# A change to a kernel

A Trainium2 kernel in raw Bass. Each change is traced through the code before it is run; then its result is given, and at the end why.

## The inputs

The reference program's inputs, by name, type and shape:

~~~text
x: float32 [32, 64, 256]
cond_1024: float32 [32, 256]
mask_BxS_ik0: int32 [32, 64]
L0_cond_norm_w: float32 [256]
L0_cond_scale_w: float32 [256, 256]
L0_cond_scale_b: float32 [256]
L0_cond_shift_w: float32 [256, 256]
L0_cond_shift_b: float32 [256]
L0_cond_qkv_w: float32 [768, 256]
L0_cond_proj_w: float32 [256, 256]
L0_cond_proj_b: float32 [256]
L0_cond_mlp_w1: float32 [2048, 256]
L0_cond_mlp_b1: float32 [2048]
L0_cond_mlp_w2: float32 [256, 1024]
L0_cond_mlp_b2: float32 [256]
~~~

## The kernel

This version passes the check below. Parts that the changes do not touch are left out, as marked.

~~~python
from contextlib import ExitStack
import concourse.bass as bass
from concourse import mybir
F32 = mybir.dt.float32
F32R = mybir.dt.float32r
I32 = mybir.dt.int32
ALU = mybir.AluOpType
ACT = mybir.ActivationFunctionType
AX_X = mybir.AxisListType.X
P = 128
BATCH, SEQ, C = 32, 64, 256
HEADS = 16
D = C // HEADS
F = 4 * C
TILES = 4
GTOK = TILES * P
GROUPS = BATCH * SEQ // GTOK
BT = P // SEQ
BG = TILES * BT
NT = GROUPS * TILES
CK = C // P
HC = HEADS // CK
FJ = F // P
PAIRS = HEADS // 2
ROWS = 4
R = P // ROWS
SCALE = float(D) ** -0.5
EPS = 1e-6
MASKED = -1.0e30
DOWN_LAG = 3
WCH = 1024
QK_AT, V_AT = 0, CK * 2 * C
W1_AT = V_AT + CK * C
W2_AT = W1_AT + CK * 2 * F
W_COLS = W2_AT + FJ * C
W_STARTS = (0, WCH, *range(W1_AT, W_COLS, WCH))
W_ENDS = W_STARTS[1:] + (W_COLS,)
W_CHUNKS = len(W_STARTS)
W_LO_DVE = (7,)
SCALE_B, SHIFT_B, NORM_W, MLP_B1 = 0, CK, 2 * CK, 3 * CK
VEC_COLS = 3 * CK + 2 * FJ
def block_kernel(nc, x, cond_t, mask, weights, proj_w, mod_w, vecs, rows, out):
    x_v = x.rearrange("(g t p) c -> g p t c", g=GROUPS, t=TILES)
    out_v = out.rearrange("(n p) c -> n p c", p=P)
    with ExitStack() as ctx:
        def sb(name, shape, dt=F32):
            return ctx.enter_context(nc.sbuf_tensor(name, shape, dt))
        def ps(name, shape):
            return ctx.enter_context(nc.psum_tensor(name, shape, F32))
        def sem(name):
            return ctx.enter_context(nc.semaphore(name))
        w_hi = sb("w_hi", [P, W_COLS], F32R)
        w_lo = sb("w_lo", [P, W_COLS], F32R)
        w_raw = sb("w_raw", [P, 2, WCH])
        w_pr = sb("w_pr", [P, CK, C])
        vec = sb("vec", [P, VEC_COLS])
# ... lines 57 to 81 left out
        x_inv = sb("x_inv", [P, TILES])
        x1 = sb("x1", [P, TILES, C])
        x1_nrm = sb("x1_nrm", [P, TILES, C])
        x1_ssq = sb("x1_ssq", [P, TILES])
        x1_pow = sb("x1_pow", [P, TILES])
        x1_inv = sb("x1_inv", [P, TILES])
        y = sb("y", [P, TILES, C])
        h_full = sb("h_full", [P, CK, GTOK])
        h1_hi = sb("h1_hi", [P, CK, GTOK], F32R)
        h1_lo = sb("h1_lo", [P, CK, GTOK], F32R)
        h2_hi = sb("h2_hi", [P, CK, GTOK], F32R)
        h2_lo = sb("h2_lo", [P, CK, GTOK], F32R)
        q_eo = sb("q_eo", [P, CK, BG, 2, SEQ])
        k_t = sb("k_t", [P, CK, GTOK])
        s_max = sb("s_max", [P, ROWS, BT * CK])
        m_hl = sb("m_hl", [P, ROWS, R], F32R)
        m_t = sb("m_t", [P, P], F32R)
        p_t = sb("p_t", [P, 2, ROWS, CK, 2, SEQ])
        v_m = sb("v_m", [P, TILES, PAIRS, 4, D])
        ones_m = sb("ones_m", [P, 4, D])
        sum_inv = sb("sum_inv", [P, BT, CK, SEQ])
        o_t = sb("o_t", [P, CK, P])
        gate = sb("gate", [P, 2, GTOK])
        half_b1 = sb("half_b1", [P, FJ])
        g_hi = sb("g_hi", [P, FJ, GTOK], F32R)
        g_lo = sb("g_lo", [P, FJ, GTOK], F32R)
        gate_tanh = w_raw[:, :, 0:GTOK]
        cond_tanh = y[:, 0, 0:CK * BATCH].rearrange("p (k b) -> p k b", k=CK)
        table_warm = y[:, 1, 0:1]
        mod_sb = p_t[:, 1].rearrange("p r c h q -> p (r c h q)").rearrange("p (s k n) -> p s k n", s=2, k=CK)
        ps_a = ps("ps_a", [P, ROWS, 512])
        ps_c = ps("ps_c", [P, 2, 512])
        ps_m = ps("ps_m", [P, 2, 512])
        wqk = [w[:, QK_AT:V_AT].rearrange("p (k n) -> p k n", k=CK) for w in (w_hi, w_lo)]
        wv = [w[:, V_AT:W1_AT].rearrange("p (k n) -> p k n", k=CK) for w in (w_hi, w_lo)]
        w1 = [w[:, W1_AT:W2_AT].rearrange("p (k n) -> p k n", k=CK) for w in (w_hi, w_lo)]
        w2 = [w[:, W2_AT:W_COLS].rearrange("p (j n) -> p j n", j=FJ) for w in (w_hi, w_lo)]
        h1, h2, g_t = (h1_hi, h1_lo), (h2_hi, h2_lo), (g_hi, g_lo)
        ps_o = ps_c[:, :, 0:P].rearrange("p b (c q) -> p b c q", c=CK)
        ps_sum = ps_c[:, :, P:2 * P].rearrange("p b (c q) -> p b c q", c=CK)
        ps_proj = ps_c[:, 0, 2 * P:2 * P + C]
        ps_max = ps_a[:, 0, 2 * P:3 * P]
        PARTS = ((0, 0), (0, 1), (1, 0))
        vec_loaded, rows_loaded, cond_loaded = sem("vec_loaded"), sem("rows_loaded"), sem("cond_loaded")
        mask_loaded, mod_loaded = sem("mask_loaded"), sem("mod_loaded")
        w_loaded = [sem("w_loaded_even"), sem("w_loaded_odd")]
        w_hi_done = sem("w_hi_done")
        w_lo_dve, w_lo_pool = sem("w_lo_dve"), sem("w_lo_pool")
        ident_ready, consts_ready = sem("ident_ready"), sem("consts_ready")
        consts_built, mask_step, mod_step = sem("consts_built"), sem("mask_step"), sem("mod_step")
        exp_tab_done, exp_tab_ready = sem("exp_tab_done"), sem("exp_tab_ready")
        cond_silu, mod_done, heads_ready = sem("cond_silu"), sem("mod_done"), sem("heads_ready")
        zeroed = sem("zeroed")
# ... lines 135 to 142 left out
        st_done, exp_done = sem("st_done"), sem("exp_done")
        v_done, v_copied = sem("v_done"), sem("v_copied")
        pv_done = sem("pv_done")
        sum_inverted, o_done = sem("sum_inverted"), sem("o_done")
# ... lines 147 to 158 left out
        block = ctx.enter_context(nc.Block())
        is0 = lambda g: isinstance(g, int) and g == 0
        def wait_w_lo(eng, s):
            if s in W_LO_DVE:
                eng.wait_ge(w_lo_dve, W_LO_DVE.index(s) + 1)
            else:
                eng.wait_ge(w_lo_pool, s + 1 - sum(v <= s for v in W_LO_DVE))
        last_banks = [ps_a[:, 2, 0:C], ps_a[:, 3, 0:C], ps_c[:, 0, 0:C], ps_c[:, 1, 0:C]]
        def v_bank(g, t):
            return (ps_m[:, t // 2] if is0(g) else ps_a[:, 2 + t // 2])[:, (t % 2) * C:(t % 2 + 1) * C]
        def k_bank(g, c):
            return ps_m[:, c, :] if g == 1 else ps_a[:, 2 + c, :]
        def row_tile(r):
            return slice(r * R, (r + 1) * R)
        @block.sync
        def _(sp):
            def load_x(g):
                if not is0(g):
                    sp.wait_ge(x_normed, TILES * g)
                    sp.wait_ge(x_biased, TILES * g)
                src = x_v[g] if isinstance(g, int) else x_v[bass.ds(g, 1)].rearrange("a p t c -> (a p) t c")
                sp.dma_start(x_in[:], src).then_inc(x_loaded, 16)
            def load_w(s):
                if s >= 2:
                    wait_w_lo(sp, s - 2)
                at, end = W_STARTS[s], W_ENDS[s]
                sp.dma_start(w_raw[:, s % 2, 0:end - at], weights[:, at:end]).then_inc(w_loaded[s % 2], 16)
            load_x(0)
            sp.dma_start(vec[:], vecs).then_inc(vec_loaded, 16)
# ... lines 188 to 196 left out
            load_x(1)
            for s in range(4, W_CHUNKS):
                load_w(s)
            def store_y(g):
                for t in range(TILES):
                    n = TILES * g + t
                    sp.wait_ge(ps_m_read, n + 2)
                    dst = out_v[n] if isinstance(n, int) else out_v[bass.ds(n, 1)].rearrange("a p c -> (a p) c")
                    sp.dma_start(dst, y[:, t, :]).then_inc(y_free, 16)
            for g in range(1, GROUPS - 1):
# ... lines 207 to 212 left out
        def _(pe):
            def product(dst, lhs, rhs, lhs_at, rhs_at, n):
                for k in range(n):
                    for a, b in PARTS:
                        last = pe.matmul(dst, lhs[a][:, k, lhs_at], rhs[b][:, k, rhs_at],
                                         start=(k == 0 and (a, b) == PARTS[0]),
                                         stop=(k == n - 1 and (a, b) == PARTS[-1]))
                return last
            def keep_warm(n, bank=ps_c):
                for _ in range(n):
                    pe.matmul(bank[:, 1, 3 * P:4 * P], ident[:], ident[:], start=True, stop=True)
            def modulation():
                pe.wait_ge(cond_silu, 1)
                pe.wait_ge(mod_loaded, 16)
                for s in range(2):
                    for m in range(CK):
                        for k in range(CK):
                            last = pe.matmul(ps_m[:, s, m * BATCH:(m + 1) * BATCH],
                                             mod_sb[:, s, k, m * P:(m + 1) * P], cond[:, k, :],
                                             start=(k == 0), stop=(k == CK - 1))
                    last.then_inc(mod_done, 1)
            def exp_table():
                pe.wait_ge(mask_step, 5)
                for b in range(BT):
                    rows_ = slice(b * SEQ, (b + 1) * SEQ)
                    mine = ident[0:BATCH, 0:BATCH].rearrange("s (n b) -> s b n", b=BT)[:, b, :]
                    pe.matmul(ps_c[rows_, 0, 0:NT], mask_bias[0:BATCH, :], mine, start=True, stop=True)
                    last = pe.matmul(ps_c[rows_, 0, NT:2 * NT], seq_scale[0:BATCH, :].broadcast_to([BATCH, SEQ]), mine,
                                     start=True, stop=True)
                last.then_inc(exp_tab_done, 1)
            def x_transposed(g, bank=ps_a):
                if bank is ps_m:
                    pe.wait_ge(v_copied, TILES)
                elif not is0(g):
                    pe.wait_ge(exp_done, TILES * g)
                for t in range(TILES):
                    pe.wait_ge(x_normed, TILES * g + t + 1)
                    for c in range(CK):
                        last = pe.transpose(bank[:, c, t * P:(t + 1) * P], x_nrm[:, t, c * P:(c + 1) * P], ident[:])
                        if t == TILES - 1:
                            last.then_inc(xt_done, 1)
            def k_proj(g, chunks=range(CK)):
                pe.wait_ge(h1_lo_done, CK * g + CK)
                if g == 1:
                    pe.wait_ge(h1_scaled, 2 * CK)
                for c in chunks:
                    product(k_bank(g, c), wqk, h1, slice(C + c * P, C + (c + 1) * P), slice(0, GTOK), CK)\
                        .then_inc(k_done, 1)
            def q_proj(g):
                pe.wait_ge(h1_scaled, CK * g + CK)
                if g == 1:
                    pe.wait_ge(exp_done, TILES)
                for c in range(CK):
                    product(ps_a[:, c, :], wqk, h1, slice(c * P, (c + 1) * P), slice(0, GTOK), CK).then_inc(q_done, 1)
            def v_proj(g, tiles):
                for t in tiles:
                    if is0(g):
                        pe.wait_ge(ps_m_read, 1)
                    else:
                        pe.wait_ge(k_copied, CK * g + t // 2 + 1)
                    product(v_bank(g, t), h1, wv, slice(t * P, (t + 1) * P), slice(0, C), CK).then_inc(v_done, 1)
            def scores(g, t):
                n = TILES * g + t
                if t == 0:
                    pe.wait_ge(q_copied, 2 * CK * (g + 1))
                    pe.wait_ge(k_copied, CK * (g + 1))
                    if not is0(g):
                        pe.wait_ge(v_copied, TILES * (g + 1))
                else:
                    pe.wait_ge(exp_done, n)
                for b in range(BT):
                    for r in range(ROWS):
                        s = r * R + BT * n + b
                        pe.matmul(ps_a[:, r, b * P:(b + 1) * P], ident_r[row_tile(r), s:s + 1].broadcast_to([R, P]),
                                  mask_row[row_tile(r), :].unsqueeze(1).broadcast_to([R, CK, SEQ]),
                                  start=(b == 0), stop=False)
                for c in range(CK):
                    for b in range(BT):
                        for r in range(ROWS):
                            at = slice(t * P + b * SEQ, t * P + (b + 1) * SEQ)
                            last = pe.matmul(ps_a[:, r, b * P + c * SEQ:b * P + (c + 1) * SEQ],
                                             q_eo[row_tile(r), c, BT * t + b].rearrange("p h q -> p (h q)"),
                                             k_t[row_tile(r), c, at], start=False,
                                             stop=(c == CK - 1 and b == BT - 1))
                last.then_inc(s_done, 1)
            def max_transposed(g, t):
                pe.wait_ge(max_split, TILES * g + t + 1)
                pe.transpose(ps_max, m_hl[:].bitcast(F32).rearrange("p r i -> p (r i)"), ident[:]).then_inc(maxt_done, 1)
            def scores_t(g, t):
                pe.wait_ge(maxt_copied, TILES * g + t + 1)
                for c in range(CK):
                    for r in range(ROWS):
                        pe.matmul(ps_a[:, r, 2 * P + c * P:2 * P + (c + 1) * P],
                                  sel[row_tile(r), c].rearrange("p b k -> p (b k)"), m_t[row_tile(r), :],
                                  start=(c == 0), stop=False)
                for c in range(CK):
                    for b in range(BT):
                        for r in range(ROWS):
                            at = slice(t * P + b * SEQ, t * P + (b + 1) * SEQ)
                            last = pe.matmul(ps_a[b * SEQ:(b + 1) * SEQ, r, 2 * P + c * P:2 * P + (c + 1) * P],
                                             k_t[row_tile(r), c, at],
                                             q_eo[row_tile(r), c, BT * t + b].rearrange("p h q -> p (h q)"),
                                             start=False, stop=(c == CK - 1))
                last.then_inc(st_done, 1)
            def p_times_v(g, t):
                n = TILES * g + t
                pe.wait_ge(exp_done, n + 1)
                if is0(n):
                    pe.wait_ge(exp_tab_ready, 1)
                    pe.wait_ge(v_copied, TILES)
                elif t == 0:
                    pe.wait_ge(h2_scaled, CK * g)
                else:
                    pe.wait_ge(o_done, n)
                    pe.wait_ge(x1_done, n)
                for hp in range(2):
                    for r in range(ROWS):
                        for b in range(BT):
                            seq = slice(b * SEQ, (b + 1) * SEQ)
                            pe.matmul(ps_c[row_tile(r), b, P:2 * P],
                                      ones_m[seq, 2 * hp:2 * hp + 2, :].rearrange("p h d -> p (h d)"),
                                      p_t[seq, n % 2, r, :, hp, :], start=(hp == 0), stop=(hp == 1))
                for c in range(CK):
                    for hp in range(2):
                        for r in range(ROWS):
                            for b in range(BT):
                                seq = slice(b * SEQ, (b + 1) * SEQ)
                                last = pe.matmul(ps_c[row_tile(r), b, c * SEQ:(c + 1) * SEQ],
                                                 v_m[seq, t, c * ROWS + r, 2 * hp:2 * hp + 2, :]
                                                 .rearrange("p h d -> p (h d)"),
                                                 p_t[seq, n % 2, r, c, hp, :], start=(hp == 0), stop=(hp == 1))
                last.then_inc(pv_done, 1)
            def projection(g, t):
                n = TILES * g + t
                pe.wait_ge(o_done, n + 1)
                if is0(n):
                    pe.wait_ge(pr_loaded, 16)
                for k in range(CK):
                    last = pe.matmul(ps_proj, o_t[:, k, :], w_pr[:, k, :], start=(k == 0), stop=(k == CK - 1))
                last.then_inc(proj_done, 1)
            def x1_transposed(g):
                pe.wait_ge(x1_normed, TILES * g + TILES)
                pe.wait_ge(x1_done, TILES * g + TILES)
                for c in range(CK):
                    for t in range(TILES):
                        last = pe.transpose(ps_c[:, c, t * P:(t + 1) * P], x1_nrm[:, t, c * P:(c + 1) * P], ident[:])
                    last.then_inc(x1t_done, 1)
            def mlp_gate(m, j, bank=ps_m, ahead=0):
                n = FJ * m + j
                if j == 0:
                    pe.wait_ge(h2_lo_done, CK * m + CK)
                if j <= ahead and bank is ps_m:
                    pe.wait_ge(ps_m_read, TILES * m + 1)
                elif j > ahead:
                    pe.wait_ge(gate_read, n - ahead)
                product(bank[:, 0, :], w1, h2, slice(j * P, (j + 1) * P), slice(0, GTOK), CK).then_inc(gate_done, 1)
            def mlp_up(m, j, bank=ps_m, ahead=0):
                n = FJ * m + j
                if j > ahead:
                    pe.wait_ge(up_read, n - ahead)
                product(bank[:, 1, :], w1, h2, slice(F + j * P, F + (j + 1) * P), slice(0, GTOK), CK)\
                    .then_inc(up_done, 1)
            def mlp_down(m, t, js=range(FJ)):
                n = TILES * m + t
                if js[0] == 0:
                    if t == 0:
                        pe.wait_ge(gate_read, FJ * m + FJ)
                    elif t == 1:
                        pe.wait_ge(up_read, FJ * m + FJ)
                    else:
                        pe.wait_ge(ps_m_read, n)
                for j in js:
                    if t == 0:
                        wait_g(m, j)
                    last = down_chunk(m, t, j, ps_m[:, t % 2, 0:C])
                if js[-1] == FJ - 1:
                    last.then_inc(down_done, 1)
            def wait_g(m, j):
                pe.wait_ge((g_lo_even, g_lo_odd)[j % 2], FJ // 2 * m + j // 2 + 1)
            def down_chunk(m, t, j, dst):
                for a, b in PARTS:
                    last = pe.matmul(dst, g_t[a][:, j, t * P:(t + 1) * P], w2[b][:, j, :],
                                     start=(j == 0 and (a, b) == PARTS[0]), stop=(j == FJ - 1 and (a, b) == PARTS[-1]))
                return last
            def last_mlp(m):
                for step in range(FJ + DOWN_LAG):
                    if step < FJ:
                        mlp_gate(m, step, (ps_a, ps_m)[step % 2], 1)
                        mlp_up(m, step, (ps_a, ps_m)[step % 2], 1)
                    j = step - DOWN_LAG
                    if j >= 0:
                        wait_g(m, j)
                        for t in range(TILES):
                            last = down_chunk(m, t, j, last_banks[t])
                            if j == FJ - 1:
                                last.then_inc(down_done, 1)
            def early(more):
                return 2 if more else 6
            def stage_x(g, m, more):
                for t in range(TILES):
                    mlp_gate(m, 2 * t)
                    max_transposed(g, t)
                    mlp_up(m, 2 * t)
                    scores_t(g, t)
                    if t > 0:
                        projection(g, t - 1)
                    mlp_gate(m, 2 * t + 1)
                    mlp_up(m, 2 * t + 1)
                    if t + 1 < TILES:
                        scores(g, t + 1)
                    elif more:
                        x_transposed(g + 1)
                    p_times_v(g, t)
            def first_group():
                scores(0, 0)
                exp_table()
                for t in range(TILES):
                    max_transposed(0, t)
                    if t == 2:
                        x_transposed(1, ps_m)
                    if t == 3:
                        k_proj(1, (0,))
                    scores_t(0, t)
                    if t > 0:
                        projection(0, t - 1)
                    if t == 3:
                        k_proj(1, (1,))
                    if t + 1 < TILES:
                        scores(0, t + 1)
                    p_times_v(0, t)
                q_proj(1)
                v_proj(1, range(TILES))
                projection(0, TILES - 1)
                scores(1, 0)
                x1_transposed(0)
            def stage_y(g, m, more):
                mlp_down(m, 0)
                projection(g, TILES - 1)
                if more:
                    mlp_down(m, 1)
                    k_proj(g + 1)
                    q_proj(g + 1)
                    x1_transposed(g)
                    mlp_down(m, 2)
                    v_proj(g + 1, range(TILES))
                    mlp_down(m, 3)
                    scores(g + 1, 0)
                else:
                    mlp_down(m, 1)
                    x1_transposed(g)
                    mlp_down(m, 2)
                    mlp_down(m, 3)
            pe.wait_ge(ident_ready, 2)
            keep_warm(10)
            modulation()
            x_transposed(0)
            keep_warm(12)
            wait_w_lo(pe, 0)
            k_proj(0)
            q_proj(0)
            wait_w_lo(pe, 1)
            v_proj(0, range(TILES))
            pe.wait_ge(consts_built, 4)
            pe.wait_ge(mask_step, 3)
            first_group()
            wait_w_lo(pe, W_CHUNKS - 1)
            wait_w_lo(pe, W_CHUNKS - 2)
            for g in range(1, GROUPS - 1):
                stage_x(g, g - 1, True)
                stage_y(g, g - 1, True)
            last = GROUPS - 1
            stage_x(last, last - 1, False)
            stage_y(last, last - 1, False)
            last_mlp(last)
        @block.scalar
        def _(act):
            act.dma_start(cond[:], cond_t).then_inc(cond_loaded, 16)
            act.dma_start(mod_sb, mod_w).then_inc(mod_loaded, 16)
            act.wait_ge(consts_ready, 1)
            act.activation(table_warm[:], neg_half[:, 0:1], ACT.Exp)
            act.wait_ge(cond_loaded, 16)
            act.activation(cond_tanh[:], cond[:], ACT.Tanh, scale=0.5).then_inc(cond_tanh_done, 1)
            def w_split_hi(s):
                act.wait_ge(w_loaded[s % 2], 16 * (s // 2 + 1))
                at, end = W_STARTS[s], W_ENDS[s]
                act.activation(w_hi[:, at:end], w_raw[:, s % 2, 0:end - at], ACT.Copy).then_inc(w_hi_done, 1)
            def x_squares(g):
                act.wait_ge(x_loaded, 16 * g + 16)
                if not is0(g):
                    act.wait_ge(xt_done, CK * g)
                    act.wait_ge(x_inverted, g)
                for t in range(TILES):
                    act.activation(x_nrm[:, t, :], x_in[:, t, :], ACT.Square, scale=1.0 / 16.0,
                                   accum_out=x_ssq[:, t:t + 1]).then_inc(x_squared, 1)
            def x_norms(g, tiles=range(TILES)):
                act.wait_ge(x_inverted, g + 1)
                act.wait_ge(x_squared, TILES * g + TILES)
                for t in tiles:
                    act.activation(x_nrm[:, t, :], x_in[:, t, :], ACT.Copy, scale=x_inv[:, t:t + 1])\
                        .then_inc(x_normed, 1)
            def h1_parts(g):
                if not is0(g):
                    act.wait_ge(v_done, TILES * g)
                for c in range(CK):
                    act.wait_ge(h1_full, CK * g + c + 1)
                    act.activation(h1_hi[:, c, :], h_full[:, c, :], ACT.Copy).then_inc(h1_hi_done, 1)
            def h2_parts(g):
                if not is0(g):
                    act.wait_ge(up_done, FJ * g)
                for c in range(CK):
                    act.wait_ge(h2_full, CK * g + c + 1)
                    act.activation(h2_hi[:, c, :], h_full[:, c, :], ACT.Copy).then_inc(h2_hi_done, 1)
            def k_copy(g):
                for c in range(CK):
                    act.wait_ge(k_done, CK * g + c + 1)
                    act.activation(k_t[:, c, :], k_bank(g, c), ACT.Copy).then_inc(k_copied, 1)
            def q_copy(g):
                if is0(g):
                    act.wait_ge(heads_ready, 2)
                for c in range(CK):
                    act.wait_ge(q_done, CK * g + c + 1)
                    for e in range(2):
                        act.activation(q_eo[:, c, :, e, :], ps_a[:, c, :].rearrange("p (s q) -> p s q", q=SEQ), ACT.Copy,
                                       scale=head_eo[:, e:e + 1]).then_inc(q_copied, 1)
            def v_copy(g):
                if is0(g):
                    act.wait_ge(zeroed, 2)
                for t in range(TILES):
                    act.wait_ge(v_done, TILES * g + t // 2 * 2 + 2)
                    if not is0(g):
                        act.wait_ge(pv_done, TILES * (g - 1) + t + 1)
                    act.activation(v_m[:, t, :, 0:4:3, :], v_bank(g, t).rearrange("p (j h d) -> p j h d", j=PAIRS, h=2),
                                   ACT.Copy).then_inc(v_copied, 1)
            def max_copy(g, t):
                act.wait_ge(maxt_done, TILES * g + t + 1)
                act.activation(m_t[:], ps_max, ACT.Copy).then_inc(maxt_copied, 1)
            def exps(g, t):
                n = TILES * g + t
                act.wait_ge(st_done, n + 1)
                if is0(n):
                    act.wait_ge(exp_tab_ready, 1)
                elif n >= 2:
                    act.wait_ge(pv_done, n - 1)
                act.activation(p_t[:, n % 2].rearrange("p r c h q -> p r (c h q)"), ps_a[:, :, 2 * P:4 * P], ACT.Exp,
                               bias=exp_tab[:, 0, n:n + 1], scale=exp_tab[:, 1, n:n + 1]).then_inc(exp_done, 1)
            def x1_squares(g, t):
                n = TILES * g + t
                act.wait_ge(x1_done, n + 1)
                if not is0(g):
                    act.wait_ge(x1t_done, CK * g)
                act.activation(x1_nrm[:, t, :], x1[:, t, :], ACT.Square, scale=1.0 / 16.0,
                               accum_out=x1_ssq[:, t:t + 1]).then_inc(x1_squared, 1)
            def x1_norm(g, t):
                act.wait_ge(x1_inverted, TILES * g + t + 1)
                act.wait_ge(x1_squared, TILES * g + t + 1)
                act.activation(x1_nrm[:, t, :], x1[:, t, :], ACT.Copy, scale=x1_inv[:, t:t + 1])\
                    .then_inc(x1_normed, 1)
            def gate_parts(m, j, bank=ps_m):
                n = FJ * m + j
                act.wait_ge(gate_done, n + 1)
                if j >= 2:
                    act.wait_ge((g_lo_even, g_lo_odd)[j % 2], FJ // 2 * m + j // 2)
                act.activation(gate_tanh[:, j % 2, :], bank[:, 0, :], ACT.Tanh, bias=half_b1[:, j:j + 1], scale=0.5)
                act.activation(gate[:, j % 2, :], bank[:, 0, :], ACT.Identity, bias=half_b1[:, j:j + 1], scale=0.5)\
                    .then_inc(gate_read, 1)
            def g_first(m, j):
                n = FJ * m + j
                act.wait_ge(g_done, n + 1)
                act.activation(g_hi[:, j, :], gate[:, j % 2, :], ACT.Copy).then_inc(g_hi_done, 1)
            def stage_x(g, m, more):
                for t in range(TILES):
                    max_copy(g, t)
                    gate_parts(m, 2 * t)
                    if t > 0:
                        g_first(m, 2 * t - 1)
                    if t == 2 or t == 3:
                        x1_norm(g, t - 2)
                    exps(g, t)
                    gate_parts(m, 2 * t + 1)
                    if t > 0:
                        x1_squares(g, t - 1)
                    g_first(m, 2 * t)
                    if more and t == 1:
                        x_squares(g + 1)
                    if more and t == 2:
                        x_norms(g + 1)
                g_first(m, FJ - 1)
                x1_norm(g, TILES - 2)
            def first_group():
                max_copy(0, 0)
                exps(0, 0)
                w_split_hi(4)
                max_copy(0, 1)
                exps(0, 1)
                x_norms(1)
                max_copy(0, 2)
                x1_squares(0, 0)
                exps(0, 2)
                x1_norm(0, 0)
                w_split_hi(5)
                max_copy(0, 3)
                x1_squares(0, 1)
                h1_parts(1)
                exps(0, 3)
                x1_norm(0, 1)
                k_copy(1)
                x1_squares(0, 2)
                w_split_hi(6)
                x1_norm(0, 2)
                q_copy(1)
                v_copy(1)
                x1_squares(0, 3)
                w_split_hi(7)
                x1_norm(0, 3)
                h2_parts(0)
            def stage_y(g, more):
                if more:
                    h1_parts(g + 1)
                x1_squares(g, TILES - 1)
                x1_norm(g, TILES - 1)
                if more:
                    k_copy(g + 1)
                    q_copy(g + 1)
                h2_parts(g)
                if more:
                    v_copy(g + 1)
            x_squares(0)
            x_norms(0)
            w_split_hi(0)
            w_split_hi(1)
            h1_parts(0)
            w_split_hi(2)
            k_copy(0)
            q_copy(0)
            v_copy(0)
            w_split_hi(3)
            x_squares(1)
            first_group()
            act.wait_ge(half_b1_ready, 1)
            for g in range(1, GROUPS - 1):
                stage_x(g, g - 1, True)
# ... lines 654 to 657 left out
            for j in range(FJ):
                if j > 0:
                    g_first(last, j - 1)
                gate_parts(last, j, (ps_a, ps_m)[j % 2])
            g_first(last, FJ - 1)
        @block.gpsimd
        def _(pool):
# ... lines 665 to 669 left out
            def x_power(g):
                if not is0(g):
                    pool.wait_ge(x_inverted, g)
                pool.wait_ge(x_squared, TILES * g + TILES)
                pool.tensor_tensor(x_pow[:], x_ssq[:], neg_half[:], ALU.pow).then_inc(x_powed, 1)
            def x_bias(g):
                pool.wait_ge(x_loaded, 16 * g + 16)
                if not is0(g):
                    pool.wait_ge(x1_done, TILES * g)
                for t in range(TILES):
                    pool.tensor_tensor(x_res[:, t, :], x_in[:, t, :], proj_b[:], ALU.add).then_inc(x_biased, 1)
            def x1_power(g, t):
                n = TILES * g + t
                pool.wait_ge(x1_squared, n + 1)
                if not is0(g):
                    pool.wait_ge(x1_inverted, n - TILES + 1)
                pool.tensor_tensor(x1_pow[:, t:t + 1], x1_ssq[:, t:t + 1], neg_half[:, t:t + 1], ALU.pow)\
                    .then_inc(x1_powed, 1)
            def y_bias(g, t):
                n = TILES * g + t
                pool.wait_ge(x1_done, n + 1)
                pool.wait_ge(y_free, 16 * TILES * g + 16)
                pool.tensor_tensor(y[:, t, :], x1[:, t, :], mlp_b2[:], ALU.add).then_inc(y_biased, 1)
            def g_second(m, j):
                pool.wait_ge(g_hi_done, FJ * m + j + 1)
                pool.tensor_tensor(g_lo[:, j, :], gate[:, j % 2, :], g_hi[:, j, :].bitcast(F32), ALU.subtract)\
                    .then_inc((g_lo_even, g_lo_odd)[j % 2], 1)
            def w_split_lo(s):
                pool.wait_ge(w_hi_done, s + 1)
                cols = slice(W_STARTS[s], W_ENDS[s])
                raw = w_raw[:, s % 2, 0:W_ENDS[s] - W_STARTS[s]]
                pool.tensor_tensor(w_lo[:, cols], raw, w_hi[:, cols].bitcast(F32), ALU.subtract)\
                    .then_inc(w_lo_pool, 1)
            def stage_x(g, m, more):
                for t in range(TILES):
                    y_bias(m, t)
                    if t > 0:
                        g_second(m, 2 * t - 1)
                    if t > 0:
                        x1_power(g, t - 1)
                    if more and t == 2:
                        x_power(g + 1)
                    g_second(m, 2 * t)
                g_second(m, FJ - 1)
            def first_group():
                x_power(1)
                w_split_lo(3)
                w_split_lo(4)
                x1_power(0, 0)
                w_split_lo(5)
                x1_power(0, 1)
                w_split_lo(6)
                x1_power(0, 2)
                x1_power(0, 3)
                x_bias(1)
            def stage_y(g, more):
                x1_power(g, TILES - 1)
                if more:
                    x_bias(g + 1)
            pool.wait_ge(consts_ready, 1)
            x_power(0)
            w_split_lo(0)
            w_split_lo(1)
            pool.wait_ge(rows_loaded, 16)
            x_bias(0)
            w_split_lo(2)
            first_group()
            for g in range(1, GROUPS - 1):
                stage_x(g, g - 1, True)
                stage_y(g, True)
            last = GROUPS - 1
            stage_x(last, last - 1, False)
            stage_y(last, False)
            for t in range(TILES):
                y_bias(last, t)
        @block.vector
        def _(dve):
            dve.memset(v_m[:], 0.0).then_inc(zeroed, 1)
            dve.memset(m_hl[:].bitcast(F32), 0.0).then_inc(zeroed, 1)
            dve.memset(ones_m[:], 0.0).then_inc(zeroed, 1)
            dve.wait_ge(ident_ready, 2)
            def heads_and_rows():
# ... lines 752 to 768 left out
                last.then_inc(consts_built, 1)
            def masks():
                dve.wait_ge(mask_loaded, 16 * ROWS)
                dve.tensor_scalar(mask_is[:], mask_raw[:], 0, None, ALU.is_equal).then_inc(mask_step, 1)
                dve.wait_ge(mask_step, 1)
                dve.tensor_reduce(all_masked[:], mask_is[:], AX_X, ALU.min).then_inc(mask_step, 1)
                dve.tensor_scalar(mask_row[:], mask_is[:], MASKED, None, ALU.mult).then_inc(mask_step, 1)
                dve.wait_ge(mask_step, 3)
                dve.tensor_scalar(seq_scale[:], all_masked[:], -SCALE, SCALE, ALU.mult, ALU.add).then_inc(mask_step, 1)
                dve.tensor_scalar(mask_bias[:], mask_is[:], all_masked[:, 0:1], MASKED, ALU.subtract, ALU.mult)\
                    .then_inc(mask_step, 1)
            def exp_table():
                dve.wait_ge(exp_tab_done, 1)
                dve.tensor_copy(exp_tab[:].rearrange("p w n -> p (w n)"), ps_c[:, 0, 0:2 * NT]).then_inc(exp_tab_ready, 1)
            def w_split_lo(s):
                dve.wait_ge(w_hi_done, s + 1)
                cols = slice(W_STARTS[s], W_ENDS[s])
                raw = w_raw[:, s % 2, 0:W_ENDS[s] - W_STARTS[s]]
                dve.tensor_tensor(w_lo[:, cols], raw, w_hi[:, cols].bitcast(F32), ALU.subtract)\
                    .then_inc(w_lo_dve, 1)
            def cond_silu_():
                dve.wait_ge(cond_tanh_done, 1)
                dve.scalar_tensor_tensor(out=cond[:], in0=cond_tanh[:], scalar=1.0, in1=cond[:], op0=ALU.add,
                                         op1=ALU.mult).then_inc(mod_step, 1)
                dve.wait_ge(mod_step, 1)
                dve.tensor_scalar(cond[:], cond[:], 0.5, None, ALU.mult).then_inc(cond_silu, 1)
            def modulation():
                dve.wait_ge(vec_loaded, 16)
                dve.wait_ge(mod_done, 2)
                for m in range(CK):
                    cols = slice(m * BATCH, (m + 1) * BATCH)
                    dve.tensor_scalar(scale_w[:, m, :], ps_m[:, 0, cols], vec[:, SCALE_B + m:SCALE_B + m + 1], 1.0,
                                      ALU.add, ALU.add).then_inc(mod_step, 1)
                    dve.tensor_scalar(shift[:, m, :], ps_m[:, 1, cols], vec[:, SHIFT_B + m:SHIFT_B + m + 1], None,
                                      ALU.add).then_inc(mod_step, 1)
                dve.wait_ge(mod_step, 2 * CK + 1)
                dve.tensor_scalar(scale_w[:], scale_w[:], 0.1, 10.0, ALU.max, ALU.min).then_inc(mod_step, 1)
                dve.wait_ge(mod_step, 2 * CK + 2)
                for m in range(CK):
                    dve.tensor_scalar(scale_w[:, m, :], scale_w[:, m, :], vec[:, NORM_W + m:NORM_W + m + 1], None,
                                      ALU.mult).then_inc(ps_m_read if m == 0 else mod_step, 1)
                dve.wait_ge(ps_m_read, 1)
                dve.wait_ge(mod_step, 3 * CK + 1)
            def by_seq(table, g, c):
                return table[:, c, bass.ds(BG * g, BG)].unsqueeze(2).broadcast_to([P, BG, SEQ])
# ... lines 814 to 823 left out
            def adaln_second(g, hi, hi_done, lo, lo_done):
                for c in range(CK):
                    dve.wait_ge(hi_done, CK * g + c + 1)
                    dve.tensor_tensor(lo[:, c, :], h_full[:, c, :], hi[:, c, :].bitcast(F32), ALU.subtract)\
                        .then_inc(lo_done, 1)
            def adaln1(g, bank=ps_a):
                if isinstance(g, int) and g < 2:
                    pass
                else:
                    dve.wait_ge(h2_lo_done, CK * (g - 1))
                adaln(g, bank, xt_done, h1_scaled, h1_full)
            def h1_second(g):
                adaln_second(g, h1_hi, h1_hi_done, h1_lo, h1_lo_done)
            def adaln2(g, more):
                if more:
                    dve.wait_ge(h1_lo_done, CK * (g + 2))
                adaln(g, ps_c, x1t_done, h2_scaled, h2_full)
            def h2_second(g):
                adaln_second(g, h2_hi, h2_hi_done, h2_lo, h2_lo_done)
            def scores_max(g, t):
                n = TILES * g + t
                dve.wait_ge(s_done, n + 1)
                dve.tensor_reduce(s_max[:], ps_a[:, :, 0:2 * P].rearrange("p r (a k) -> p r a k", k=SEQ), AX_X, ALU.max)\
                    .then_inc(max_done, 1)
                dve.wait_ge(max_done, n + 1)
                dve.tensor_copy(m_hl[:, :, 0:BT * CK], s_max[:]).then_inc(max_hi, 1)
                dve.wait_ge(max_hi, n + 1)
                dve.tensor_tensor(m_hl[:, :, BT * CK:2 * BT * CK], s_max[:], m_hl[:, :, 0:BT * CK].bitcast(F32),
                                  ALU.subtract).then_inc(max_split, 1)
            def normalise_o(g, t):
                n = TILES * g + t
                dve.wait_ge(pv_done, n + 1)
                dve.reciprocal(sum_inv[:], ps_sum).then_inc(sum_inverted, 1)
                dve.wait_ge(sum_inverted, n + 1)
                if not is0(n):
                    dve.wait_ge(proj_done, n)
                dve.tensor_tensor(o_t[:].rearrange("p c (b q) -> p b c q", b=BT), ps_o, sum_inv[:], ALU.mult)\
                    .then_inc(o_done, 1)
            def x1_add(g, t):
                n = TILES * g + t
                dve.wait_ge(proj_done, n + 1)
                dve.wait_ge(x_biased, n + 1)
                if not is0(g):
                    dve.wait_ge(y_biased, n - TILES + 1)
                dve.tensor_tensor(x1[:, t, :], ps_proj, x_res[:, t, :], ALU.add).then_inc(x1_done, 1)
            def x_clamp(g):
                if not is0(g):
                    dve.wait_ge(x_normed, TILES * g)
                dve.wait_ge(x_powed, g + 1)
                dve.tensor_scalar(x_inv[:], x_pow[:], 1.0 / EPS, None, ALU.min).then_inc(x_inverted, 1)
            def x1_clamp(g, t):
                n = TILES * g + t
                if not is0(g):
                    dve.wait_ge(x1_normed, n - TILES + 1)
                dve.wait_ge(x1_powed, n + 1)
                dve.tensor_scalar(x1_inv[:, t:t + 1], x1_pow[:, t:t + 1], 1.0 / EPS, None, ALU.min)\
                    .then_inc(x1_inverted, 1)
            def gate_up(m, j, bank=ps_m):
                n = FJ * m + j
                dve.wait_ge(up_done, n + 1)
                dve.wait_ge(gate_read, n + 1)
                dve.scalar_tensor_tensor(out=gate[:, j % 2, :], in0=bank[:, 1, :],
                                         scalar=vec[:, MLP_B1 + FJ + j:MLP_B1 + FJ + j + 1], in1=gate[:, j % 2, :],
                                         op0=ALU.add, op1=ALU.mult).then_inc(up_read, 1)
            def gated(m, j):
                n = FJ * m + j
                dve.wait_ge(up_read, n + 1)
                dve.scalar_tensor_tensor(out=gate[:, j % 2, :], in0=gate_tanh[:, j % 2, :], scalar=1.0,
                                         in1=gate[:, j % 2, :], op0=ALU.add, op1=ALU.mult).then_inc(g_done, 1)
            def g_second(m, j):
                dve.wait_ge(g_hi_done, FJ * m + j + 1)
                dve.tensor_tensor(g_lo[:, j, :], gate[:, j % 2, :], g_hi[:, j, :].bitcast(F32), ALU.subtract)\
                    .then_inc((g_lo_even, g_lo_odd)[j % 2], 1)
            def y_add(m, t, bank=None):
                n = TILES * m + t
                dve.wait_ge(down_done, n + 1)
                dve.wait_ge(y_biased, n + 1)
                dve.tensor_tensor(y[:, t, :], ps_m[:, t % 2, 0:C] if bank is None else bank, y[:, t, :], ALU.add).then_inc(ps_m_read, 1)
            def stage_x(g, m, more):
                for t in range(TILES):
                    gate_up(m, 2 * t)
                    if t > 0:
                        x1_add(g, t - 1)
                    gated(m, 2 * t)
                    gate_up(m, 2 * t + 1)
                    if t + 1 < TILES:
                        scores_max(g, t + 1)
                    normalise_o(g, t)
                    gated(m, 2 * t + 1)
                    if t > 0:
                        x1_clamp(g, t - 1)
                    if more and t == 2:
                        x_clamp(g + 1)
            def first_group():
                scores_max(0, 0)
                exp_table()
                scores_max(0, 1)
                normalise_o(0, 0)
                x_clamp(1)
                x1_add(0, 0)
                scores_max(0, 2)
                normalise_o(0, 1)
                x1_clamp(0, 0)
                adaln1(1, ps_m)
                x1_add(0, 1)
                scores_max(0, 3)
                normalise_o(0, 2)
                h1_second(1)
                x1_clamp(0, 1)
                x1_add(0, 2)
                normalise_o(0, 3)
                x1_clamp(0, 2)
                x1_add(0, 3)
                w_split_lo(7)
                x1_clamp(0, 3)
                adaln2(0, True)
                scores_max(1, 0)
                h2_second(0)
            def stage_y(g, m, more):
                if more:
                    adaln1(g + 1)
                x1_add(g, TILES - 1)
                if more:
                    h1_second(g + 1)
                x1_clamp(g, TILES - 1)
                y_add(m, 0)
                if more:
                    y_add(m, 1)
                adaln2(g, more)
                if not more:
                    y_add(m, 1)
                h2_second(g)
                y_add(m, 2)
                y_add(m, 3)
                if more:
                    scores_max(g + 1, 0)
            heads_and_rows()
            cond_silu_()
            x_clamp(0)
            modulation()
            masks()
            adaln1(0)
            h1_second(0)
            dve.tensor_scalar(half_b1[:], vec[:, MLP_B1:MLP_B1 + FJ], 0.5, None, ALU.mult).then_inc(half_b1_ready, 1)
            first_group()
            for g in range(1, GROUPS - 1):
                stage_x(g, g - 1, True)
                stage_y(g, g - 1, True)
            last = GROUPS - 1
            stage_x(last, last - 1, False)
            stage_y(last, last - 1, False)
            for j in range(FJ):
                gate_up(last, j, (ps_a, ps_m)[j % 2])
                gated(last, j)
                g_second(last, j)
            for t in range(TILES):
                y_add(last, t, last_banks[t])
def kernel(x, cond_1024, mask_BxS_ik0, L0_cond_norm_w, L0_cond_scale_w, L0_cond_scale_b, L0_cond_shift_w,
           L0_cond_shift_b, L0_cond_qkv_w, L0_cond_proj_w, L0_cond_proj_b, L0_cond_mlp_w1, L0_cond_mlp_b1,
           L0_cond_mlp_w2, L0_cond_mlp_b2):
    import numpy as np
    import concourse.bacc as bacc
    from concourse.bass_utils import run_bass_kernel_spmd
    def by_input(w):
        w = np.asarray(w)
        return w.T.reshape(-1, P, w.shape[0]).transpose(1, 0, 2).reshape(P, -1)
    def columns(v):
        return np.asarray(v).reshape(-1, P).T
    qkv = np.asarray(L0_cond_qkv_w)
    arrays = {
# ... lines 994 to 1005 left out
    for name, a in arrays.items():
        arrays[name] = np.ascontiguousarray(a)
        args[name] = nc.dram_tensor(name, a.shape, mybir.dt.from_np(a.dtype), kind="ExternalInput").ap()
    args["out"] = nc.dram_tensor("out", (BATCH * SEQ, C), F32, kind="ExternalOutput").ap()
# ... lines 1010 to 1013 left out
~~~

## The check

Each version is built for the chip and then run in the instruction-level simulator with its race detector on. The run must end, and the outputs must be finite and agree with the reference within bounds. A version can fail by a data race, a semaphore race, a deadlock, NaN or inf, wrong values, a read of memory that it has not written, or a refusal by the build. The simulator fills memory that was never written with NaN and refuses most reads of bytes that still belong to an earlier tile.

## Change 1, to the kernel above

~~~diff
--- before.py
+++ after.py
@@ -105,7 +105,7 @@
         half_b1 = sb("half_b1", [P, FJ])
         g_hi = sb("g_hi", [P, FJ, GTOK], F32R)
         g_lo = sb("g_lo", [P, FJ, GTOK], F32R)
-        gate_tanh = w_raw[:, :, 0:GTOK]
+        gate_tanh = sb("gate_tanh", [P, 2, GTOK])
         cond_tanh = y[:, 0, 0:CK * BATCH].rearrange("p (k b) -> p k b", k=CK)
         table_warm = y[:, 1, 0:1]
         mod_sb = p_t[:, 1].rearrange("p r c h q -> p (r c h q)").rearrange("p (s k n) -> p s k n", s=2, k=CK)
@@ -426,25 +426,29 @@
             def first_group():
                 scores(0, 0)
                 exp_table()
+                pe.wait_ge(v_copied, TILES)
+                keep_warm(6, ps_m)
                 for t in range(TILES):
                     max_transposed(0, t)
-                    if t == 2:
-                        x_transposed(1, ps_m)
-                    if t == 3:
-                        k_proj(1, (0,))
                     scores_t(0, t)
-                    if t > 0:
+                    if t == 0:
+                        keep_warm(5, ps_m)
+                    else:
                         projection(0, t - 1)
                     if t == 3:
-                        k_proj(1, (1,))
+                        k_proj(1)
                     if t + 1 < TILES:
                         scores(0, t + 1)
                     p_times_v(0, t)
+                    if t == 0:
+                        keep_warm(4, ps_m)
+                    if t == 1:
+                        x_transposed(1, ps_m)
                 q_proj(1)
+                projection(0, TILES - 1)
                 v_proj(1, range(TILES))
-                projection(0, TILES - 1)
+                x1_transposed(0)
                 scores(1, 0)
-                x1_transposed(0)
             def stage_y(g, m, more):
                 mlp_down(m, 0)
                 projection(g, TILES - 1)
@@ -466,7 +470,7 @@
             keep_warm(10)
             modulation()
             x_transposed(0)
-            keep_warm(12)
+            keep_warm(28)
             wait_w_lo(pe, 0)
             k_proj(0)
             q_proj(0)
@@ -475,10 +479,12 @@
             pe.wait_ge(consts_built, 4)
             pe.wait_ge(mask_step, 3)
             first_group()
-            wait_w_lo(pe, W_CHUNKS - 1)
-            wait_w_lo(pe, W_CHUNKS - 2)
+            wait_w_lo(pe, W_CHUNKS - 3)
             for g in range(1, GROUPS - 1):
                 stage_x(g, g - 1, True)
+                if g == 1:
+                    wait_w_lo(pe, W_CHUNKS - 2)
+                    wait_w_lo(pe, W_CHUNKS - 1)
                 stage_y(g, g - 1, True)
             last = GROUPS - 1
             stage_x(last, last - 1, False)
@@ -496,12 +502,12 @@
                 act.wait_ge(w_loaded[s % 2], 16 * (s // 2 + 1))
                 at, end = W_STARTS[s], W_ENDS[s]
                 act.activation(w_hi[:, at:end], w_raw[:, s % 2, 0:end - at], ACT.Copy).then_inc(w_hi_done, 1)
-            def x_squares(g):
+            def x_squares(g, tiles=range(TILES)):
                 act.wait_ge(x_loaded, 16 * g + 16)
                 if not is0(g):
                     act.wait_ge(xt_done, CK * g)
                     act.wait_ge(x_inverted, g)
-                for t in range(TILES):
+                for t in tiles:
                     act.activation(x_nrm[:, t, :], x_in[:, t, :], ACT.Square, scale=1.0 / 16.0,
                                    accum_out=x_ssq[:, t:t + 1]).then_inc(x_squared, 1)
             def x_norms(g, tiles=range(TILES)):
@@ -585,17 +591,17 @@
                     gate_parts(m, 2 * t)
                     if t > 0:
                         g_first(m, 2 * t - 1)
-                    if t == 2 or t == 3:
+                    if t > 1:
                         x1_norm(g, t - 2)
                     exps(g, t)
                     gate_parts(m, 2 * t + 1)
                     if t > 0:
                         x1_squares(g, t - 1)
                     g_first(m, 2 * t)
-                    if more and t == 1:
-                        x_squares(g + 1)
-                    if more and t == 2:
-                        x_norms(g + 1)
+                    if more and t < 2:
+                        x_squares(g + 1, (2 * t, 2 * t + 1))
+                    if more and t > 1:
+                        x_norms(g + 1, (2 * t - 4, 2 * t - 3))
                 g_first(m, FJ - 1)
                 x1_norm(g, TILES - 2)
             def first_group():
@@ -606,25 +612,25 @@
                 exps(0, 1)
                 x_norms(1)
                 max_copy(0, 2)
+                exps(0, 2)
                 x1_squares(0, 0)
-                exps(0, 2)
-                x1_norm(0, 0)
                 w_split_hi(5)
                 max_copy(0, 3)
+                x1_norm(0, 0)
+                h1_parts(1)
                 x1_squares(0, 1)
-                h1_parts(1)
                 exps(0, 3)
                 x1_norm(0, 1)
+                x1_squares(0, 2)
                 k_copy(1)
-                x1_squares(0, 2)
-                w_split_hi(6)
                 x1_norm(0, 2)
                 q_copy(1)
+                x1_squares(0, 3)
+                x1_norm(0, 3)
                 v_copy(1)
-                x1_squares(0, 3)
+                h2_parts(0)
+                w_split_hi(6)
                 w_split_hi(7)
-                x1_norm(0, 3)
-                h2_parts(0)
             def stage_y(g, more):
                 if more:
                     h1_parts(g + 1)
@@ -710,7 +716,6 @@
                     if more and t == 2:
                         x_power(g + 1)
                     g_second(m, 2 * t)
-                g_second(m, FJ - 1)
             def first_group():
                 x_power(1)
                 w_split_lo(3)
@@ -718,10 +723,10 @@
                 x1_power(0, 0)
                 w_split_lo(5)
                 x1_power(0, 1)
-                w_split_lo(6)
                 x1_power(0, 2)
                 x1_power(0, 3)
                 x_bias(1)
+                w_split_lo(6)
             def stage_y(g, more):
                 x1_power(g, TILES - 1)
                 if more:
@@ -908,12 +913,16 @@
                     gate_up(m, 2 * t + 1)
                     if t + 1 < TILES:
                         scores_max(g, t + 1)
-                    normalise_o(g, t)
-                    gated(m, 2 * t + 1)
+                        normalise_o(g, t)
+                        gated(m, 2 * t + 1)
+                    else:
+                        gated(m, 2 * t + 1)
+                        normalise_o(g, t)
                     if t > 0:
                         x1_clamp(g, t - 1)
                     if more and t == 2:
                         x_clamp(g + 1)
+                g_second(m, FJ - 1)
             def first_group():
                 scores_max(0, 0)
                 exp_table()
@@ -924,21 +933,21 @@
                 scores_max(0, 2)
                 normalise_o(0, 1)
                 x1_clamp(0, 0)
-                adaln1(1, ps_m)
                 x1_add(0, 1)
                 scores_max(0, 3)
+                adaln1(1, ps_m)
                 normalise_o(0, 2)
                 h1_second(1)
                 x1_clamp(0, 1)
                 x1_add(0, 2)
+                x1_clamp(0, 2)
                 normalise_o(0, 3)
-                x1_clamp(0, 2)
                 x1_add(0, 3)
-                w_split_lo(7)
                 x1_clamp(0, 3)
                 adaln2(0, True)
+                h2_second(0)
                 scores_max(1, 0)
-                h2_second(0)
+                w_split_lo(7)
             def stage_y(g, m, more):
                 if more:
                     adaln1(g + 1)
@@ -961,9 +970,9 @@
             cond_silu_()
             x_clamp(0)
             modulation()
-            masks()
             adaln1(0)
             h1_second(0)
+            masks()
             dve.tensor_scalar(half_b1[:], vec[:, MLP_B1:MLP_B1 + FJ], 0.5, None, ALU.mult).then_inc(half_b1_ready, 1)
             first_group()
             for g in range(1, GROUPS - 1):
~~~

### Trace

1. The diff, hunk by hunk.
   - `gate_tanh` becomes its own tensor, 2·512·4 = 4096 B per partition, instead of a view of `w_raw`.
   - PE `first_group`: a `v_copied` wait and `keep_warm(..., ps_m)` are added. `x_transposed(1, ps_m)` moves to the end of t=1, and `k_proj(1)` runs whole at t=3. The tail becomes q_proj, projection, v_proj, x1_transposed, scores.
   - `keep_warm(12)` becomes 28. The PE waits on weight chunks 6 and 7 move behind `stage_x(1)`, with chunk 5 awaited before it.
   - ACT: `x_squares` takes tiles, squares and norms are split over t, and `first_group` is reordered with splits 6 and 7 last.
   - Pool: `g_second(m, 7)` is removed and `w_split_lo(6)` goes last.
   - DVE: at t=3 `gated` precedes `normalise_o`, and `g_second(m, 7)` is added. `first_group` is reordered, `w_split_lo(7)` goes last, and `masks()` runs after `h1_second(0)`.

2. Space. The printed large tensors come to about 173,500 B: weights 61,440, w_raw 8192, g_hi/g_lo 32,768, and the rest. Some declarations are left out, so no total can be formed. Three more 4 KiB x tensors and small constants would give roughly 192,000 B, and 4 KiB more stays well under the ≈208 KiB the Trainium skill's SBUF page calls usable. `gate_tanh` is written by the Tanh in `gate_parts` before `gated` reads it.

3. Weight chunks. W_STARTS is (0, 1024, 1536, 2560, 3584, 4608, 5632, 6656), eight chunks. w1 is columns 1536..5632, chunks 2 to 5; w2 is chunks 6 and 7. `wait_w_lo(pe, 5)` means `w_lo_pool >= 6`; Pool splits 0,1,2,3,4,5,6 in order, so six increments cover 0..5. `stage_x(1)` reads only w1. Chunk 6 needs pool 7 and chunk 7 needs dve 1; both waits precede `stage_y(1)`, the first w2 reader. Each lo split waits on `w_hi_done >= s+1`, which carries w_hi too.
   Does late splitting of 6 and 7 collide with Tanh writes? Not once `gate_tanh` has left `w_raw`. SP loads 6 and 7 wait for lo 4 and lo 5 only, so `load_x(2)` is not held by the late splits.

4. Warm-up matmuls. They write `ps_m[:, 1, 384:512]`. Group 0 V tiles 2 and 3 lie in that bank, and ACT reads them. `pe.wait_ge(v_copied, TILES)` stands before the first, so those reads have ended. The modulation readers ended before `ps_m_read` 1. The next ps_m reader is `adaln1(1, ps_m)`, after the transposes that PE issues behind the last warm-up. No group is open in that bank when `start=True` clears bits. The 28 earlier ones write ps_c bank 1 before any reader of ps_c exists.

5. First group by hand, looking for a cycle.
   - t=0,1: PE reaches `x_transposed(1)` needing x_normed 8. ACT has `x_norms(1)` right after `exps(0,1)`, needing x_inverted 2. DVE gives it after `normalise_o(0,0)`, whose pv_done 1 is earlier on PE. Pool's x_powed 2 needs x_squared 8, already issued.
   - t=2: ACT does max_copy 2, exps 2, squares(0,0). DVE `x1_clamp(0,0)` waits for that via Pool, whose lo split 4 has hi 4 behind it. DVE's `scores_max(0,2)` is ahead of the clamp, so exps 2 can run.
   - t=3: `scores_max(0,3)` needs s_done 4, which needs exp_done 3: present. `adaln1(1)` gives h1_full 4. ACT, after max_copy 3 and `x1_norm(0,0)`, splits h1. DVE's `h1_second(1)` follows `normalise_o(0,2)`, whose pv_done 3 came before PE's t=3. Then exps 3, and PE's `k_proj(1)` gets h1_lo_done 4.

6. Does `x1_clamp(0,2)`, now before `normalise_o(0,3)`, block? It needs x1_powed 3, so x1_squared 3. ACT issues squares(0,2) before `k_copy(1)`; it needs x1_done 3, from projection(0,2), which PE issues before k_proj. Pool is past split 5, whose hi part ACT did before max_copy 3. This clears.

7. Tail. `q_proj(1)` waits exp_done 4. projection(0,3) waits o_done 4, and pv_done 4 is earlier on PE. `x1_add(0,3)`, squares(0,3) and norm(0,3) follow. ACT can reach them since q_done 4 precedes the projection on PE. v_proj waits k_copied 3 and 4, given before. Its ps_a banks 2 and 3 were last read by exps 3, covered by q_proj's wait. `x1_transposed(0)` waits x1_normed 4 and x1_done 4, so ps_c is free of DVE reads. `scores(1,0)` waits q_copied 8, k_copied 4, v_copied 8, so ps_a is drained. `h2_second(0)` needs ACT's `h2_parts(0)`, which sits behind `v_copy(1)` and depends on no score. Lo split 7 waits w_hi_done 8, issued last on ACT.

8. h_full reuse: `adaln2(0, True)` waits h1_lo_done 4, which follows ACT's read of h_full by h1_hi_done. `k_proj(1)` overwrites ps_m after h1_scaled 4. The bodies of adaln and some declarations are left out; nothing is concluded from them.

9. `masks()` later: `exp_table` needs mask_step 5, scores need 3. Before it, DVE waits only on xt_done and h1_hi_done, which PE and ACT give without masks. No cycle among printed lines.

10. Split squares, g=1: at t=0 ACT writes x_nrm tiles 0 and 1 after xt_done 4 and x_inverted 2, so the transposes and x_power's read of x_ssq are done. At t=1 it squares tiles 2 and 3, giving x_squared 12, which Pool's x_power(2) awaits. Norms of tiles 0,1 at t=2 and 2,3 at t=3 both need x_inverted 3, from DVE's t=2. PE's `x_transposed(2)` needs x_normed 12; ACT reaches tiles 2,3 after g_first(6) and squares(1,2), neither needing pv_done 8. Group 2 repeats this with larger counts; group 3 has more=False.

11. Within each of m=0, 1, 2, `g_lo_odd` now has two incrementing engines. Can a wait be met by the wrong one? Pool does j=1,3,5 and DVE j=7. DVE's waits g_hi_done 8m+8, issued by ACT after `gate_parts(m,7)` waited g_lo_odd 4m+3, so Pool's j=5 is counted. Pool's next j=1 waits g_hi_done 8(m+1)+2, which needs DVE's `gated(m+1, 1)`; that needs the next gate matmuls, behind PE's g_lo_odd 4m+4 wait in `mlp_down(m,0)`. Totally ordered.
   For m=0, value 4 comes only with DVE's increment. `gate[:, 1]` is rewritten only after that same PE wait.

12. DVE t=3: `gated(7)` needs up_read only. `g_second(m,7)` waits for ACT's g_first(7), behind x_norms and g_first(6). ACT needs nothing DVE has after that point, and x1_clamp(g,2) precedes it. Both inputs are full-partition SBUF tensors.

13. Forecast: no fault found. The riskiest accesses are the shared `g_lo_odd` count, closed by `act.wait_ge((g_lo_even, g_lo_odd)[j % 2], ...)` with `dve.wait_ge(g_hi_done, ...)`, and the ps_m warm-ups, closed by `pe.wait_ge(v_copied, TILES)`. The remaining doubt lies in left-out declarations. The version should pass.

Verdict before the run: it passes the check (chance of passing: 88 in 100).

### Result

The version passed the check. It also gave the right result on a Trainium2 chip.

## Why change 1 passed

A near version deadlocked:

~~~text
DeadlockException: Deadlock detected!
simulate(): machine quiescent with 12 timeline(s) still parked — deadlock:
  Core 0: PL waits for ACT, ACT waits for PE, PE waits for DVE, DVE waits for PL.
  Core 0: PL is stuck at I-3681 (TensorTensor, kernel.py:694): x1_squared (Sem154) is 1 and must be >= 2. ACT I-3172 (Activation, kernel.py:571) would add 1, but comes 3 instructions after I-3167, where ACT is stuck; 14 more instructions would add to it.
  Core 0: ACT is stuck at I-3167 (Activation, kernel.py:556): maxt_done (Sem142) is 3 and must be >= 4. PE I-623 (Matmult, kernel.py:300) would add 1, but comes 7 instructions after I-615, where PE is stuck; 12 more instructions would add to it.
[cut]
~~~

From that version to this one:

~~~diff
--- before.py
+++ after.py
@@ -437,5 +437,5 @@
                         projection(0, t - 1)
                     if t == 3:
-                        k_proj(1, (1,))
+                        k_proj(1)
                     if t + 1 < TILES:
                         scores(0, t + 1)
@@ -445,6 +445,4 @@
                     if t == 1:
                         x_transposed(1, ps_m)
-                    if t == 2:
-                        k_proj(1, (0,))
                 q_proj(1)
                 projection(0, TILES - 1)
@@ -620,7 +618,7 @@
                 max_copy(0, 3)
                 x1_norm(0, 0)
+                h1_parts(1)
                 x1_squares(0, 1)
                 exps(0, 3)
-                h1_parts(1)
                 x1_norm(0, 1)
                 x1_squares(0, 2)
@@ -940,6 +938,6 @@
                 adaln1(1, ps_m)
                 normalise_o(0, 2)
+                h1_second(1)
                 x1_clamp(0, 1)
-                h1_second(1)
                 x1_add(0, 2)
                 x1_clamp(0, 2)
~~~

The easiest break is the group 1 K projection inside `first_group`. `k_proj(1)` waits for `h1_lo_done` 4, and that count needs ACT's `h1_parts(1)` and DVE's `h1_second(1)`. ACT reaches `h1_parts(1)` only after `max_copy(0, 3)`, which needs `maxt_done` 4.

In this version PE issues `max_transposed(0, 3)` first in t=3 and `k_proj(1)` later, so that count comes. `h1_second(1)` follows `normalise_o(0, 2)`, which needs nothing from the K projection.

The near version called `k_proj(1, (0,))` at the end of t=2, ahead of `max_transposed(0, 3)`. The message shows ACT stuck with `maxt_done` 3 and Pool with `x1_squared` 1 of 2. Those fit `max_copy(0, 3)` and `x1_power(0, 1)`. DVE waits for Pool, likely in `x1_clamp(0, 1)`, which stood ahead of `h1_second(1)`; PE waits for DVE, likely on `h1_lo_done`.

The rule comes from the code and the message: an engine stuck at a wait never reaches the later increment that frees it. Moving only `h1_second(1)` up would not have sufficed, since `h1_parts(1)` also sat behind `max_copy(0, 3)`; that variant was not run.

The trace in hindsight. The forecast was right. Step 5 decided it: at t=3 it follows `max_copy` 3, `h1_parts(1)`, `h1_second(1)` and `k_proj(1)`. It does not walk `x1_clamp(0, 1)`, the likely DVE link in the near version's cycle.

Step 9 is false in "DVE waits only on xt_done and h1_hi_done". Ahead of `masks()` DVE also waits for `ident_ready`, `cond_tanh_done`, `x_powed`, `vec_loaded` and `mod_done`, among others; none of these named waits needs the masks. Its claim also rests on the left-out body of `adaln`.

Step 2's "roughly 192,000 B" rests on left-out declarations; its 173,500 recounts to 173,560. The result settles the doubts about space and left-out lines for this build.

To carry over. When a projection moves across loop trips in a hand-ordered multi-engine pipeline, walk its operand chain back through each engine's queue, and check that no producer stands behind a wait that only a later PE instruction satisfies.
